# A change to a kernel

A Trainium2 kernel in raw Bass. Each change is traced through the code before it is run; then its result is given, and at the end why.

## The inputs

From the reference program:

~~~python
kernel_name = 'mk_conv_preact_d2_conv_nchw256_r2_dc9fe8'
~~~

The reference program's inputs, by name, type and shape:

~~~text
x: float32 [2, 128, 128, 128]
L0_conv_Wa: float32 [128, 128]
L0_conv_ba: float32 [128]
L0_conv_Wb: float32 [128, 128]
L0_conv_bb: float32 [128]
L0_conv_Wg: float32 [128, 128]
L0_conv_bg: float32 [128]
L0_conv_Wo: float32 [128, 128]
L0_conv_bo: float32 [128]
L1_conv_w_off: float32 [18, 128, 3, 3]
L1_conv_b_off: float32 [18]
L1_conv_w_def: float32 [128, 128, 3, 3]
~~~

## The kernel

This version passes the check below. Parts that the changes do not touch are left out, as marked.

~~~python
from contextlib import ExitStack
import concourse.bass as bass
from concourse import mybir
IMGS, CH, HH, WW = 2, 128, 128, 128
P = 128
GC = 4
GROUPS = IMGS * CH // GC
GPI = CH // GC
FG = GC * WW
TAPS, NOFF = 9, 18
REACH = 2
MARGIN = REACH + 1
BR, WC, UW = 8, 4, 64
# ... lines 14 to 22 left out
SRC_R, SRC_C = BR + 2 * MARGIN, WC + 2 * REACH
# ... lines 24 to 36 left out
EPS = 1e-5
TINY = 1e-30
# ... lines 39 to 49 left out
RAW_AT = 96
CONST_AT = RAW_AT + NOFF
# ... lines 52 to 54 left out
TROWS = 3
# ... lines 56 to 70 left out
PIXEL_SCALE, WEIGHT_TOP = 128.0, 8192.0
DEF, OFF = 0, 1
def wait(eng, sem, n):
    if isinstance(n, int) and n <= 0:
        return
    eng.wait_ge(sem, n)
# ... lines 77 to 85 left out
def preact_conv_kernel(nc, x, Wa, ba, Wb, bb, Wg, bg, Wo, bo, w_off, b_off, w_def,
                       ident_d, group_mask_d, select_d, select_all_d, coords_d, out):
    with ExitStack() as ctx:
        def sb(name, shape, dt=F32):
            return ctx.enter_context(nc.sbuf_tensor(name, shape, dt))
        def sem(name):
            return ctx.enter_context(nc.semaphore(name))
        x1_pad = nc.dram_tensor("x1_pad", [IMGS, CH, BLOCKS * RB, PADC], F32, kind="Internal").ap()
        hat_y = nc.dram_tensor("hat_y", [AHEAD, TROWS, SRC_R * COPIES, 2, CHUNK], F32,
                               kind="Internal").ap()
        hat_x = nc.dram_tensor("hat_x", [AHEAD, SRC_C, TROWS, 2, CHUNK], F32,
                               kind="Internal").ap()
        pairs = [ctx.enter_context(nc.psum_tensor(f"pair{i}", [P, 2, 512], F32)) for i in range(2)]
        bank = [pairs[0][:, 0], pairs[0][:, 1], pairs[1][:, 0], pairs[1][:, 1]]
        bank += [ctx.enter_context(nc.psum_tensor(f"bank{i}", [P, 512], F32))[:]
                 for i in range(4, 8)]
        XR, BATCH = 8, 4
        ident = sb("ident", [P, P])
        group_mask = sb("group_mask", [P, GPI])
        average = sb("average", [P, P])
# ... lines 106 to 125 left out
        w_top_all, w_scale, unscale = (sb(n, [P, 2]) for n in ("w_top_all", "w_scale", "unscale"))
        select = sb("select", [SUM_ROWS, 2, P], F16)
        BR2 = XR // BATCH
        XA = 6
        weights = sb("weights", [P, 2, 2 * TAPS, CW])
        xg = (weights[:, 1].rearrange("p k c -> p (k c)")[:, 0:XR * FG]
# ... lines 132 to 141 stand in the diff
                                  for n in ("samples_hi", "samples_lo"))
        xT_hi, xT_lo = (samples_lo[:].rearrange("p s k c -> p (s k c)")[:, i * FG:(i + 1) * FG]
                        for i in range(2))
# ... lines 145 to 150 stand in the diff
        hy_far, hx_far = (t.rearrange("p (k c) -> p k c", k=TAPS) for t in (hy_flat, hx_flat))
        x1g = (hy_flat[:, 0:BATCH * GC * PADC]
               .rearrange("p (s f w) -> p s f w", s=BATCH, f=GC))
# ... lines 154 to 156 left out
        mv1 = sb("mv1", [P, BR2, BATCH, 2])
        mv2 = sb("mv2", [P, GROUPS, 2])
        mg2 = sb("mg2", [P, GROUPS, 2])
        devs = sb("devs", [P, GROUPS])
        devs2 = sb("devs2", [P, GROUPS])
        vare2 = sb("vare2", [P, GROUPS])
        picked = sb("picked", [P, 2, IMGS, GPI])
        stats_c = sb("stats_c", [P, 2, IMGS])
        norm_c = sb("norm_c", [P, 2, IMGS])
        norm_band = sb("norm_band", [P, 2, IMGS, BPI])
        raw = sb("raw", [P, RING * RB, PADC])
        far_raw = raw[:, 0:SRC_R, :].rearrange("p r w -> p (r w)")
# ... lines 169 to 182 left out
        chosen = (zT_flat[:, (2 + TAPS) * P:(3 + TAPS) * P].bitcast(BF16)
# ... lines 184 to 194 left out
        bias_row, bias_rest = (y[0:1, 0, i * 2 * P:(i + 1) * 2 * P] for i in range(2))
# ... lines 196 to 212 left out
        in_f32 = sem("in_f32")
        in_off = sem("in_off")
        in_def = sem("in_def")
        const_set = sem("const_set")
        cleared = sem("cleared")
        in_select = sem("in_select")
        in_bias = sem("in_bias")
        bias_set = sem("bias_set")
# ... lines 221 to 223 left out
        rows_copied = sem("rows_copied")
        x_in = [sem(f"x_in{s}") for s in range(XR)]
        x1_out = [sem(f"x1_out{s}") for s in range(BATCH)]
# ... lines 227 to 240 stand in the diff
        xT_ready = sem("xT_ready")
        xT_hi_ready = sem("xT_hi_ready")
        xT_lo_ready = sem("xT_lo_ready")
# ... lines 244 to 284 left out
        scaling = sem("scaling")
# ... lines 286 to 303 left out
        def general(eng, band, per_band, at_start=None, before_image=None, before_band=None):
            eng.wait_ge(flags_ready, 2)
            needed = eng.value_load(any_flag[:], min_val=0, max_val=1)
            with eng.If(needed != 0):
                if at_start:
                    at_start()
                with eng.Fori(0, IMGS) as img:
# ... lines 311 to 326 left out
        def batch_ahead(g, s):
            if s % BATCH != 2:
                return None
            if isinstance(g, int):
                c = g // BATCH + 1
# ... lines 332 to 337 stand in the diff
            v = g + 1 - a
            na = (TGROUPS + 1) // 2
            return n * na + a, n * (TGROUPS - na) + v
# ... lines 341 to 370 left out
        def _(sp):
# ... lines 372 to 379 left out
            for dst, src in ((w_abg[:, 0], Wa), (w_abg[:, 1], Wb), (w_abg[:, 2], Wg), (w_o[:], Wo),
# ... lines 381 to 384 left out
                             (ident[:], ident_d), (group_mask[:], group_mask_d)):
                sp.dma_start(dst, src).then_inc(in_f32, 16)
# ... lines 387 to 390 left out
            sp.dma_start(bias_off[0:NOFF, :],
                         b_off.rearrange("(p a) -> p a", a=1)).then_inc(in_off, 16)
            sp.dma_start(parts[CONE:KROWS, :], coords_d).then_inc(in_off, 16)
# ... lines 394 to 396 left out
            sp.dma_start(ramps[CONST_AT:CONST_AT + 1, :], coords_d[0:1]).then_inc(in_select, 16)
            def load_ramp(row, of, columns, source):
                for h in range(2):
                    sp.dma_start(
                        ramps[row:row + 1, :].rearrange("p (w h r) -> p h w r", h=2, r=HR)
                        [:, h, columns],
                        coords_d[of:of + 1, :].rearrange("p (w h r) -> p w h r", h=2, r=HR)
                        [:, source, h],
                        allow_slow_non_contiguous=True).then_inc(in_select, 16)
            for i in range(BIAS_PARTS):
                sp.dma_start(ramps[BIAS_AT + i:BIAS_AT + i + 1, :],
                             coords_d[0:1]).then_inc(in_select, 16)
            load_ramp(CONST_AT + 1, 1, slice(0, UW), slice(0, UW))
            load_ramp(CONST_AT + 2, 2, slice(0, UW), slice(0, UW))
            for kx in range(1, RAMPS):
# ... lines 412 to 448 stand in the diff
                             .rearrange("g r f w -> (g r) f w"),
                             x1g[:, s % BATCH]).then_inc(x1_out[s % BATCH], 16)
            def group(g, s):
                if isinstance(g, int) and g == 5:
                    sp.wait_ge(select_set, SELECT_STEPS - 2)
                    sp.dma_start(chosen[RAW_AT:RAW_AT + NOFF], chosen[0:NOFF]
                                 ).then_inc(in_select, 16)
                if isinstance(g, int) and g == GROUPS - XR:
                    sp.wait_ge(bias_set, BIAS_STEPS)
# ... lines 458 to 460 left out
                                     ).then_inc(bias_placed, 16)
                if not isinstance(g, int) or g + XR < GROUPS:
# ... lines 463 to 468 stand in the diff
                sp.wait_ge(x1_out[s], 16 * GROUPS // BATCH)
            sp.wait_ge(pad_out, 16 * 3 * IMGS)
            def load_block(block):
                if block >= IMGS * BLOCKS:
# ... lines 473 to 484 left out
            def spread_hats(n):
                sp.wait_ge(*hats_landed(n))
                for i in range(PIECES):
                    h, g = divmod(i, TROWS)
                    wait(sp, weights_ready, PIECES * (n - 1) + i + 1)
                    top = g + h * HR
                    rows, columns = (slice(top * SRC_C, (top + NEAR_R) * SRC_C),
                                     slice(i * CHUNK, (i + 1) * CHUNK))
                    sp.dma_start(
# ... lines 494 to 496 left out
                        .broadcast_to([COPIES * NEAR_R, SRC_C // COPIES, CHUNK])
                    ).then_inc(hat_in[i], 16)
                    sp.dma_start(
                        hx_flat[rows, columns],
                        hat_x[n % AHEAD, :, g, h].rearrange("(b a) c -> b a c", b=1)
                        .broadcast_to([NEAR_R, SRC_C, CHUNK])).then_inc(hat_in[i], 16)
            def store_hats(n):
                sp.wait_ge(hats_ready, n + 1)
                for h in range(2):
                    columns = slice(h * HALF, (h + 1) * HALF)
                    for copy in range(COPIES):
                        sp.dma_start(
                            hat_y[n % AHEAD].rearrange("g (r o) h c -> (g r) o h c", o=COPIES)
                            [:, copy, h].rearrange("a (k c) -> a k c", k=TROWS),
                            hats[0:Y_ROWS, 0, columns]).then_inc(hat_out[n % AHEAD], 16)
                    sp.dma_start(
                        hat_x[n % AHEAD].rearrange("r g h c -> (r g) h c")
                        [:, h].rearrange("a (k c) -> a k c", k=TROWS),
# ... lines 515 to 522 left out
            for n in range(BANDS + 2):
                if n >= 2 and n % SIDES == 1:
                    store_y(n - 2)
                for block in range(IMGS * BLOCKS):
# ... lines 527 to 538 left out
            def far_band_io(img, b, side, n):
                at = MARGIN + side * UW
                sp.dma_start(far_raw, x1_pad[bass.ds(img, 1), :, bass.ds(b * BR, SRC_R), :]
# ... lines 542 to 559 left out
        def _(pe):
            pe.wait_ge(const_set, 2)
            def spread_rows():
                pe.wait_ge(in_f32, 160)
                nc.tensor.matmul(bank[B_B][:, 0:P], ones_row[:], row_b[:], start=True, stop=True)
                nc.tensor.matmul(bank[B_B][:, P:2 * P], ones_row[:], row_o[:], start=True,
# ... lines 566 to 579 stand in the diff
                    pe.wait_ge(x_in[s], 16 * (g // XR + 1))
                else:
                    pe.wait_ge(x_in[s], (g - s) * (16 // XR) + 16)
                for f in range(GC):
                    mm = nc.tensor.transpose(bank[B_T][:, f * P:(f + 1) * P],
                                             xg[:, s, f * WW:(f + 1) * WW], ident[:])
                mm.then_inc(x_turned, 1)
            def gate(g):
                wait(pe, gated_ready, g + 1)
                wait(pe, x1_ready, g)
                for f in range(GC):
                    mm = nc.tensor.matmul(bank[B_O][:, f * P:(f + 1) * P],
# ... lines 592 to 597 stand in the diff
            pe.wait_ge(abg, 2)
            for j in range(3):
                mm = nc.tensor.transpose(bank[B_W][0:1, j * P:(j + 1) * P], abg_most[:, j:j + 1],
                                         ident[:])
# ... lines 602 to 604 left out
            nc.tensor.matmul(bank[B_W][:, 0:3], ones_row[:], abg_top[:], start=True,
                             stop=True).then_inc(abg, 1)
            pe.wait_ge(abg, ABG_STEPS)
            def group(g, s):
                known = isinstance(g, int)
# ... lines 610 to 615 left out
                ahead = batch_ahead(g, s)
                if ahead:
                    mean_sum(*ahead)
                if not known or g + 1 < GROUPS:
# ... lines 620 to 647 left out
                if known and g == 4:
                    pe.wait_ge(scaling, 4)
                    for j in (DEF, OFF):
                        mm = nc.tensor.transpose(bank[B_W][0:1, j * P:(j + 1) * P],
                                                 w_most[:, j:j + 1], ident[:])
                    mm.then_inc(scaling, 1)
                elif known and g == 6:
                    pe.wait_ge(scaling, 6)
                    nc.tensor.matmul(bank[B_W][:, 0:2], ones_row[:], w_top[:], start=True,
                                     stop=True).then_inc(scaling, 1)
            over(pe, XR, XR, GROUPS, XR, group)
            gate(GROUPS - 1)
            pe.wait_ge(mv2_ready, GROUPS)
# ... lines 661 to 720 left out
            def convolve_offsets(left):
                q = 4
                for k in range(TAPS):
                    ky, kx = k // 3, k % 3
# ... lines 725 to 733 left out
            def convolve_offset_parts(n):
                q = 4
                for i in range(3 * TAPS):
# ... lines 737 to 740 left out
                    ky, kx = k // 3, k % 3
# ... lines 742 to 752 left out
            pe.wait_ge(scaling, W_STEPS)
            bands(pe, {"c": conv, "Q": locate, "s": sample, "T": turn_windows, "O": offsets})
            pe.wait_ge(far_step, 1)
            nc.tensor.transpose(bank[B_OFF][0:BANDS, 0:P], farthest[:],
                                ident[:]).then_inc(far_step, 1)
            pe.wait_ge(far_step, 3)
            nc.tensor.transpose(bank[B_OFF][0:1, 0:BANDS], far_band[:],
                                ident[0:BANDS, 0:BANDS]).then_inc(far_step, 1)
            def far_band_products(img, b, side, n):
# ... lines 762 to 766 left out
                with pe.Fori(0, HH) as h:
                    row = n * HH + h
                    pe.wait_ge(g_row_ready, row + 2)
                    nc.tensor.transpose(bank[B_CONV][:, 0:P], row_z,
                                        ident[:]).then_inc(g_row_turned, 1)
# ... lines 772 to 793 left out
        def _(act):
            act.wait_ge(const_set, 3)
            nc.scalar.activation(sigmoid_of[:], minus_half[:, 0:1], ACT.Sigmoid)
            act.wait_ge(in_f32, 160)
            def norm_x(g, s):
                wait(act, x_turned, g + 1)
                if isinstance(g, int):
                    act.wait_ge(nb_ready, g // BATCH + 1)
                else:
                    act.wait_ge(nb_ready, (g - s) // BATCH + s // BATCH + 1)
                wait(act, xT_lo_ready, g)
                nc.scalar.activation(xT[:], bank[B_T], ACT.Identity,
                                     bias=nbias[:, s // BATCH, s % BATCH:s % BATCH + 1],
                                     scale=rstd[:, s // BATCH, s % BATCH:s % BATCH + 1]
                                     ).then_inc(xT_ready, 1)
            def high_x(g):
# ... lines 810 to 821 stand in the diff
                                     scale=abg_unscale[:, 0:1]).then_inc(aT_ready, 1)
                if ahead:
                    high_x(g + 1)
# ... lines 825 to 828 left out
            over(act, XR, XR, GROUPS, XR, group)
            def make_z(n, u, half):
                block = first_block(n)
                first = block % RING * RB
                whole = min(SRC_R, RING * RB - first)
                rows, at = (slice(0, whole), first) if half == 0 else (slice(whole, SRC_R), 0)
                if half == 0:
                    for needed in range(block, block + -(-SRC_R // RB)):
# ... lines 837 to 841 left out
                patches = bass.AP(tensor=first_row.tensor, offset=first_row.offset,
                                  ap=[first_row.ap[0], [WC, WINDOWS],
                                      [PADC, rows.stop - rows.start], [1, SRC_C]])
# ... lines 845 to 848 left out
                if rows.stop == SRC_R:
                    done.then_inc(z_ready, 1)
            def cast_z(n, u, half):
# ... lines 852 to 857 left out
                for needed in range(block, block + -(-(SRC_R - REACH) // RB)):
# ... lines 859 to 907 left out
            act.wait_ge(scaling, W_STEPS)
# ... lines 909 to 912 left out
        def _(dve):
            nc.vector.memset(average[:], 1.0 / P).then_inc(const_set, 1)
            nc.vector.memset(ones_row[:], 1.0).then_inc(const_set, 1)
            nc.vector.memset(minus_half[:], -0.5).then_inc(const_set, 1)
            def row_stats(g, s):
                if isinstance(g, int):
                    dve.wait_ge(x_in[s], 16 * (g // XR + 1))
                else:
                    dve.wait_ge(x_in[s], (g - s) * (16 // XR) + 16)
# ... lines 922 to 949 stand in the diff
                wait(dve, xbo_ready, g + 1)
                r = s % BATCH
                if isinstance(g, int):
# ... lines 953 to 956 left out
                nc.vector.tensor_tensor(
                    h, bank[B_O].rearrange("p (f w) -> p f w", f=GC),
                    x_bo[:, s % 2, :].rearrange("p (f w) -> p f w", f=GC),
                    ALU.add).then_inc(x1_ready, 1)
# ... lines 961 to 970 left out
            def largest_abg():
                dve.wait_ge(in_f32, 160)
                nc.vector.scalar_tensor_tensor(out=w_abg_work[:], in0=w_abg[:], scalar=-1.0,
                                               in1=w_abg[:], op0=ALU.mult,
# ... lines 975 to 978 left out
            def scale_abg():
                dve.wait_ge(abg, 3)
                nc.vector.tensor_reduce(
                    abg_top[:], bank[B_W][0:1, 0:3 * P].rearrange("p (j c) -> p j c", j=3),
                    AX.X, ALU.max).then_inc(abg, 1)
                dve.wait_ge(abg, 5)
                nc.vector.tensor_scalar(abg_top_all[:], bank[B_W][:, 0:3], TINY, None,
                                        ALU.max).then_inc(abg, 1)
                dve.wait_ge(abg, 7)
                nc.vector.tensor_scalar(abg_unscale[:], abg_top_all[:],
                                        1 / (PIXEL_SCALE * WEIGHT_TOP), None, ALU.mult)
                for j in range(3):
                    ins = nc.vector.tensor_scalar(w_abg_work[:, j], w_abg[:, j],
                                                  abg_scale[:, j:j + 1], WEIGHT_TOP, ALU.mult,
                                                  ALU.mult)
# ... lines 994 to 997 left out
                nc.vector.tensor_tensor(w_abg_lo[:], w_abg_work[:], w_abg_hi[:],
                                        ALU.subtract).then_inc(abg, 1)
            def scale_weights(g):
                if g == 2:
                    dve.wait_ge(in_def, 32)
                    dve.wait_ge(in_off, IN_OFF)
                    for j in (DEF, OFF):
                        nc.vector.scalar_tensor_tensor(
                            out=w_work[j], in0=w_flat[j], scalar=-1.0, in1=w_flat[j],
                            op0=ALU.mult, op1=ALU.max).then_inc(scaling, 1)
                elif g == 3:
                    dve.wait_ge(scaling, 2)
                    for j in (DEF, OFF):
                        nc.vector.tensor_reduce(w_most[:, j:j + 1], w_work[j], AX.X,
                                                ALU.max).then_inc(scaling, 1)
                elif g == 4:
                    dve.wait_ge(select_set, 2)
                    for t in range(TROWS):
                        at = t * TROWS * SRC_R
                        nc.vector.tensor_copy(
                            chosen[0:RAW_AT, 0, at:at + TROWS * SRC_R]
                            .rearrange("p (o k) -> p o k", k=TROWS),
                            select_all[0:RAW_AT, :, 0:SRC_R]
                            .rearrange("p (g k d) o -> p g d o k", g=TROWS, d=2)[:, t, 0])
                    nc.vector.tensor_copy(
                        chosen[0:RAW_AT, 1, 0:SRC_C * TAPS].rearrange("p (o k) -> p o k", k=TAPS),
                        select_all[0:RAW_AT, :, 0:SRC_C]
                        .rearrange("p (k d) o -> p d o k", d=2)[:, 1]).then_inc(select_set, 2)
                    for q in range(0, RAW_AT, 32):
                        nc.vector.tensor_copy(chosen[q:q + 32, 1, RAW_AT:RAW_AT + NOFF],
                                              ident[q:q + 32, q:q + NOFF]).then_inc(select_set, 1)
                elif g == 5:
                    dve.wait_ge(scaling, 5)
# ... lines 1031 to 1053 stand in the diff
                    dve.wait_ge(rows_spread, 1)
                    nc.vector.tensor_copy(all_b[:], bank[B_B][:, 0:P])
                    nc.vector.tensor_copy(all_o[:], bank[B_B][:, P:2 * P]
# ... lines 1057 to 1060 left out
            def group(g, s):
                known = isinstance(g, int)
                ahead = not known or g + XA < GROUPS
# ... lines 1064 to 1071 stand in the diff
                    out=bm[:].rearrange("p (f l) -> p f l", f=GC),
                    in0=bank[B_B].rearrange("p (f l) -> p f l", f=GC),
                    scalar=abg_unscale[:, 1:2],
                    in1=all_b[:].rearrange("p (f l) -> p f l", f=1).broadcast_to([P, GC, P]),
                    op0=ALU.mult, op1=ALU.add).then_inc(bm_ready, 1)
                if ahead:
                    row_stats(g + XA, t)
                if batch:
                    variance(*batch)
                if behind:
                    if ahead:
                        dve.wait_ge(bn_done, g + XA + 1)
                    add_x(g - 1, (s - 1) % XR)
                if ahead:
# ... lines 1086 to 1091 stand in the diff
                if behind:
# ... lines 1093 to 1100 stand in the diff
                        keep_x1_means(g - 1, (s - 1) % XR)
                if known:
                    scale_weights(g)
            over(dve, XR, XR, GROUPS, XR, group)
            last = (GROUPS - 1, (GROUPS - 1) % XR)
            add_x(*last)
            dve.wait_ge(bn2_done, GROUPS)
# ... lines 1108 to 1110 left out
            nc.vector.tensor_copy(mg2[:].rearrange("p g k -> p (g k)"),
                                  bank[B_ST][:, 0:2 * GROUPS]).then_inc(final, 1)
            dve.wait_ge(final, 2)
            nc.vector.tensor_tensor(devs[:], mv2[:, :, 0], mg2[:, :, 0],
                                    ALU.subtract).then_inc(final, 1)
            dve.wait_ge(final, 3)
            nc.vector.tensor_tensor(devs2[:], devs[:], devs[:], ALU.mult).then_inc(final, 1)
            dve.wait_ge(final, 5)
            nc.vector.scalar_tensor_tensor(
                out=vare2[:], in0=bank[B_ST][:, 2 * GROUPS:3 * GROUPS], scalar=EPS,
                in1=mg2[:, :, 1], op0=ALU.add, op1=ALU.add).then_inc(final, 1)
            dve.wait_ge(final, 6)
            for j, per_group in enumerate((vare2[:], mg2[:, :, 0])):
                nc.vector.tensor_tensor(
                    picked[:, j], per_group.rearrange("p (b g) -> p b g", b=IMGS),
                    group_mask[:].rearrange("p (b g) -> p b g", b=1)
                    .broadcast_to([P, IMGS, GPI]), ALU.mult).then_inc(final, 1)
            dve.wait_ge(final, 8)
            for j in range(2):
                nc.vector.tensor_reduce(stats_c[:, j, :], picked[:, j], AX.X,
                                        ALU.add).then_inc(final, 1)
            dve.wait_ge(final, 11)
            nc.vector.scalar_tensor_tensor(
                out=norm_c[:, 1, :], in0=stats_c[:, 1, :], scalar=-1.0, in1=norm_c[:, 0, :],
                op0=ALU.mult, op1=ALU.mult).then_inc(final, 1)
            dve.wait_ge(final, 12)
            for j in range(2):
                nc.vector.tensor_scalar(
                    norm_band[:, j],
                    norm_c[:, j, :].rearrange("p (b n) -> p b n", n=1)
                    .broadcast_to([P, IMGS, BPI]), PIXEL_SCALE, None, ALU.mult).then_inc(final, 1)
            dve.wait_ge(pad_out, 16 * 3 * IMGS)
            nc.vector.memset(hx_flat, 0.0).then_inc(hats_cleared, 1)
            for r in range(BATCH):
                dve.wait_ge(x1_out[r], 16 * GROUPS // BATCH)
            nc.vector.memset(hy_flat, 0.0).then_inc(hats_cleared, 1)
            def split_offsets(n, u, _):
                dve.wait_ge(off_far, n + 1)
                wait(dve, off_split, n)
                nc.vector.scalar_tensor_tensor(
                    out=offs_sum[0:SUMS, :], in0=bank[B_OFF][0:SUMS, :],
                    scalar=unscale[0:SUMS, OFF:OFF + 1], in1=offs_far[0:SUMS, :],
                    op0=ALU.mult, op1=ALU.add).then_inc(off_summed, 1)
# ... lines 1154 to 1164 left out
            def copy_samples_lo(n, u, p):
# ... lines 1166 to 1169 left out
                nc.vector.scalar_tensor_tensor(
                    out=samples_lo[:, u, :, c0:c1], in0=sampled_step(n, p),
                    scalar=1.0, in1=samples_hi[:, u, :, c0:c1],
                    op0=ALU.mult, op1=ALU.subtract).then_inc(lows_ready, 1)
            def split_z(n, u, half):
# ... lines 1175 to 1177 left out
                nc.vector.tensor_tensor(z_lo[:], z_near[:], z_hi[:],
                                        ALU.subtract).then_inc(z_lo_ready, 1)
# ... lines 1180 to 1210 left out
            dve.wait_ge(scaling, W_STEPS)
# ... lines 1212 to 1231 left out
            def next_row(img, b):
                dve.wait_ge(band_row_set, img + b + 1)
                nc.vector.tensor_scalar(band_row[:], band_row[:], float(BR), None,
                                        ALU.add).then_inc(band_row_set, 1)
                dve.wait_ge(band_row_set, img + b + 2)
                after_wait(dve)
            def far_band_weights(img, b, side, n):
# ... lines 1239 to 1268 left out
                with dve.Fori(0, HH) as h:
# ... lines 1270 to 1278 left out
                    for k in range(TAPS):
# ... lines 1280 to 1291 left out
                        nc.vector.tensor_tensor(far_weights, far_hats[:, 0, :],
                                                far_hats[:, 1, :],
                                                ALU.mult).then_inc(g_weights_ready, 1)
                        dve.wait_ge(g_sampled, row * TAPS + k + 1)
                        nc.vector.tensor_tensor(samples[:, k, :], bank[B_S[0]],
                                                samples[:, k, :], ALU.add).then_inc(g_added, 1)
# ... lines 1298 to 1301 left out
                nc.vector.tensor_tensor(
# ... lines 1303 to 1305 left out
                    ALU.add).then_inc(g_y_ready, 1)
# ... lines 1307 to 1314 left out
        def _(pool):
# ... lines 1316 to 1318 left out
            nc.gpsimd.memset(chosen, 0.0).then_inc(select_set, 1)
            nc.gpsimd.memset(ramps[:], 0.0).then_inc(select_set, 1)
            nc.gpsimd.memset(pad_rows, BELOW_ALL).then_inc(pad_set, 1)
            nc.gpsimd.memset(farthest[:], 0.0)
            nc.gpsimd.memset(woff[:], 0.0)
            nc.gpsimd.memset(bias_row, 0.0).then_inc(bias_set, 1)
            nc.gpsimd.memset(x1g, BELOW_ALL).then_inc(cleared, 1)
            pool.wait_ge(const_set, 3)
            def inverse_root(c, s):
                pool.wait_ge(vare_ready, c + 1)
                nc.gpsimd.tensor_tensor(rstd[:, s], vare[:, s], minus_half[:, 0:BATCH],
                                        ALU.pow).then_inc(rstd_ready, 1)
            inverse_root(0, 0)
# ... lines 1332 to 1335 left out
            def low_x(g):
                wait(pool, xT_hi_ready, g + 1)
                nc.gpsimd.tensor_tensor(xT_lo[:], xT[:], xT_hi[:],
                                        ALU.subtract).then_inc(xT_lo_ready, 1)
            low_x(0)
            def split_bias(step):
                if step == 0:
                    pool.wait_ge(in_bias, 16)
                    of = bias_row[:, P + RAW_AT:P + CONST_AT]
                    nc.gpsimd.tensor_copy(
                        bias_row[:, 0:Y_ROWS].rearrange("p (g o k) -> p g o k", g=TROWS, k=TROWS),
                        of.rearrange("p (g k d o) -> p g d o k", g=TROWS, k=TROWS, o=1)[:, :, 0]
                        .broadcast_to([1, TROWS, SRC_R, TROWS])).then_inc(bias_set, 1)
                    nc.gpsimd.tensor_copy(
                        bias_row[:, P:P + X_ROWS].rearrange("p (o k) -> p o k", k=TAPS),
                        of.rearrange("p (k d o) -> p d o k", d=2, o=1)[:, 1]
                        .broadcast_to([1, SRC_C, TAPS])).then_inc(bias_set, 1)
                pool.wait_ge(bias_set, step + 3)
                left = bias_row if step < 2 else bias_rest
                if step % 2 == 0:
                    nc.gpsimd.tensor_copy(bias_parts[:, step // 2], left).then_inc(bias_set, 1)
                else:
                    nc.gpsimd.tensor_tensor(bias_rest, left, bias_parts[:, step // 2],
                                            ALU.subtract).then_inc(bias_set, 1)
# ... lines 1360 to 1365 stand in the diff
                    pool.wait_ge(x_in[s], (g - s) * (16 // XR) + 16)
                wait(pool, x1_ready, g - 1)
                nc.gpsimd.tensor_tensor(
                    x_bo[:, s % 2, :].rearrange("p (f w) -> p f w", f=GC),
# ... lines 1370 to 1377 stand in the diff
                if step == 0:
                    pool.wait_ge(scaling, 8)
                    nc.gpsimd.tensor_tensor(w_scale[:], w_top_all[:], minus_one[:, 0:2],
                                            ALU.pow).then_inc(scaling, 1)
                elif step == 1:
                    pool.wait_ge(scaling, 9)
                    for j in (DEF, OFF):
                        nc.gpsimd.tensor_scalar(
                            w_work[j], w_flat[j], w_scale[:, j:j + 1], WEIGHT_TOP,
                            ALU.mult, ALU.mult).then_inc(scaling, 1)
                elif step == 2:
                    pool.wait_ge(scaling, 11)
                    for j in (DEF, OFF):
                        nc.gpsimd.tensor_copy(w_his[j], w_split[j]).then_inc(scaling, 1)
                elif step == 3:
                    pool.wait_ge(scaling, 13)
                    for j in (DEF, OFF):
                        nc.gpsimd.tensor_tensor(w_los[j], w_split[j], w_his[j],
                                                ALU.subtract).then_inc(scaling, 1)
                    nc.gpsimd.tensor_scalar(
                        unscale[:], w_top_all[:], 1 / (PIXEL_SCALE * WEIGHT_TOP), None,
                        ALU.mult).then_inc(scaling, 1)
            over(pool, XR, XR, GROUPS, XR, group)
            pool.wait_ge(final, 10)
            nc.gpsimd.tensor_tensor(norm_c[:, 0, :], stats_c[:, 0, :], minus_half[:, 0:IMGS],
                                    ALU.pow).then_inc(final, 1)
            for kx in range(3):
                for c0, c1 in ((0, kx * HR), (kx * HR + HALF, CW)):
                    if c0 < c1:
                        nc.gpsimd.memset(by_column_tap(weights)[0:WPIX, :, :, kx, c0:c1],
                                         0.0).then_inc(edges_set, 1)
            def weigh(n, u, i):
# ... lines 1410 to 1416 left out
                first = weights[0:WPIX, u, i * TROWS, :]
                to = bass.AP(tensor=first.tensor, offset=first.offset,
                             ap=[first.ap[0], [CW + HR, TROWS], [1, HALF]])
                nc.gpsimd.tensor_tensor(to, hy_all[0:WPIX, i * TROWS:(i + 1) * TROWS, :],
                                        hx_all[0:WPIX, i * TROWS:(i + 1) * TROWS, :],
                                        ALU.mult).then_inc(weights_ready, 1)
            def low_offsets(n, u, _):
# ... lines 1424 to 1429 left out
                nc.gpsimd.tensor_tensor(offs_parts[64:64 + SUMS, :], offs_sum[0:SUMS, :],
                                        offs_parts[0:SUMS, :], ALU.subtract).then_inc(off_split, 1)
# ... lines 1432 to 1474 left out
~~~

## The check

Each version is built for the chip and then run in the instruction-level simulator with its race detector on. The run must end, and the outputs must be finite and agree with the reference within bounds. A version can fail by a data race, a semaphore race, a deadlock, NaN or inf, wrong values, a read of memory that it has not written, or a refusal by the build. The simulator fills memory that was never written with NaN and refuses most reads of bytes that still belong to an earlier tile.

## Change 1, to the kernel above

~~~diff
--- before.py
+++ after.py
@@ -132,10 +132,8 @@
               .rearrange("p (s c) -> p s c", s=XR))
         st6 = sb("st6", [P, XR, 6])
         mv = sb("mv", [P, BR2, BATCH, 2])
-        mg = sb("mg", [P, BR2, BATCH, 2])
-        spread = sb("spread", [P, BR2, BATCH])
-        dev, dev2, vare, rstd, nbias = (sb(n, [P, BR2, BATCH])
-                                        for n in ("dev", "dev2", "vare", "rstd", "nbias"))
+        dev2, vare, rstd, nbias = (sb(n, [P, BR2, BATCH])
+                                   for n in ("dev2", "vare", "rstd", "nbias"))
         z = sb("z", [P, 2, WINDOWS, SRC_R, SRC_C])
         ramps = z[:, 0].rearrange("p w r c -> p (w r c)")[:, 0:BW // 2].bitcast(BF16)
         samples_hi, samples_lo = (sb(n, [P, 2, 2 * TAPS, CW], F16)
@@ -145,6 +143,7 @@
         unused = samples_hi[:].rearrange("p s k c -> p (s k c)")[:, 0:16 * FG].bitcast(F32)
         x_bo = unused[:, 0:2 * FG].rearrange("p (s c) -> p s c", s=2)
         w_abg_work = unused[:, 7 * FG:7 * FG + 3 * P].rearrange("p (j c) -> p j c", j=3)
+        centring = unused[:, 7 * FG + 3 * P:8 * FG]
         xT, aT, gT, bm, gated = (unused[:, i * FG:(i + 1) * FG] for i in range(2, 7))
         hy_all, hx_all = (sb(n, [P, 2 * TAPS, HALF]) for n in ("hy_all", "hx_all"))
         hy_flat, hx_flat = (t[:].rearrange("p k c -> p (k c)") for t in (hy_all, hx_all))
@@ -227,14 +226,12 @@
         pad_set = sem("pad_set")
         pad_out = sem("pad_out")
         bn_done = sem("bn_done")
+        centring_set = sem("centring_set")
         mv_ready = sem("mv_ready")
         mean_summed = sem("mean_summed")
-        mg_ready = sem("mg_ready")
-        dev_ready = sem("dev_ready")
         dev2_ready = sem("dev2_ready")
         var_summed = sem("var_summed")
         vare_ready = sem("vare_ready")
-        spread_ready = sem("spread_ready")
         rstd_ready = sem("rstd_ready")
         nb_ready = sem("nb_ready")
         x_turned = sem("x_turned")
@@ -332,6 +329,9 @@
                 return (c, c % BR2) if c < GROUPS // BATCH else None
             return ((g - s) // BATCH + s // BATCH + 1, (s // BATCH + 1) % BR2)
         B_T, B_A, B_B, B_G, B_AB, B_O, B_ST, B_W = range(8)
+        sums = bank[B_ST][:, 0:2 * BATCH].rearrange("p (g k) -> p g k", k=2)
+        means, variances = sums[:, :, 0], sums[:, :, 1]
+        devs_of = bank[B_ST][:, 2 * BATCH:3 * BATCH]
         B_OFF, B_CONV, B_ZT, B_S = 0, 2, 3, (4, 5, 6, 7)
         def zT_copied(n, g):
             a = sum(1 for h in range(g + 1) if h % 2 == 0)
@@ -412,37 +412,49 @@
                 load_ramp(CONST_AT + 2 + kx, 2, slice(0, UW - kx), slice(kx, UW))
                 load_ramp(CONST_AT + 2 + kx, 2, slice(UW - kx, UW), slice(UW % WC, UW % WC + kx))
             own = (select_d.rearrange("p (g k) (c r) -> p g c r k", g=TROWS, r=SRC_R))
-            sp.dma_start(chosen[CONST_AT + 1:CONST_AT + 2, 0, 0:SRC_R * TAPS],
-                         coords_d[0:1, 0:SRC_R * TAPS]).then_inc(in_select, 16)
-            for g in range(TROWS):
+            across = chosen[:, 1, 0:SRC_C * TAPS].rearrange("p (c k) -> p c k", k=TROWS)
+            def load_own(g):
                 at = g * TROWS * SRC_R
                 sp.dma_start(
                     chosen[CONST_AT:CONST_AT + 1, 0, at:at + TROWS * SRC_R]
                     .rearrange("p (o k) -> p o k", k=TROWS),
                     own[OWN:OWN + 1, g, 0:1].rearrange("p c r k -> p (c r) k"),
                     allow_slow_non_contiguous=True).then_inc(in_select, 16)
-            across = chosen[:, 1, 0:SRC_C * TAPS].rearrange("p (c k) -> p c k", k=TROWS)
-            for kx in range(TROWS):
+            def load_across(kx):
                 row = CONST_AT + 2 + kx
                 sp.dma_start(across[row:row + 1, :, kx:kx + 1],
                              coords_d[0:1, 0:SRC_C * TROWS].rearrange("p (c k) -> p c k", k=1),
                              allow_slow_non_contiguous=True).then_inc(in_select, 16)
-            for k in range(TAPS):
+            def load_tap(k):
                 sp.dma_start(
                     chosen[CONST_AT:CONST_AT + 1, 1, 0:SRC_C * TAPS]
                     .rearrange("p (c k) -> p c k", k=TAPS)[:, :, k:k + 1],
                     own[AXIS_ROWS + OWN:AXIS_ROWS + OWN + 1, 0, :, 0, 0:1],
                     allow_slow_non_contiguous=True).then_inc(in_select, 16)
-            sp.wait_ge(bias_set, 1)
-            sp.dma_start(bias_row[:, P + RAW_AT:P + CONST_AT],
-                         b_off.rearrange("(p a) -> p a", p=1)).then_inc(in_bias, 16)
-            sp.wait_ge(pad_set, 1)
-            for b in range(IMGS):
+            def load_bias():
+                sp.wait_ge(bias_set, 1)
+                sp.dma_start(bias_row[:, P + RAW_AT:P + CONST_AT],
+                             b_off.rearrange("(p a) -> p a", p=1)).then_inc(in_bias, 16)
+            def pad_image(b):
+                sp.wait_ge(pad_set, 1)
                 for r in (0, PADR - MARGIN):
                     sp.dma_start(x1_pad[b, :, r:r + MARGIN, :].rearrange("c r w -> c (r w)"),
                                  pad_rows).then_inc(pad_out, 16)
                 sp.dma_start(x1_pad[b, :, PADR:, :].rearrange("c r w -> c (r w)"),
                              pad_rows[:, 0:(BLOCKS * RB - PADR) * PADC]).then_inc(pad_out, 16)
+            def constants(g):
+                if g == 0:
+                    load_bias()
+                    sp.dma_start(chosen[CONST_AT + 1:CONST_AT + 2, 0, 0:SRC_R * TAPS],
+                                 coords_d[0:1, 0:SRC_R * TAPS]).then_inc(in_select, 16)
+                if g < TROWS:
+                    load_own(g)
+                    load_across(g)
+                    for k in range(g * TROWS, (g + 1) * TROWS):
+                        load_tap(k)
+                for b in range(IMGS):
+                    if g == TROWS + b:
+                        pad_image(b)
             def store_x1(g, s):
                 wait(sp, x1_ready, g + 1)
                 sp.dma_start(x1_groups[bass.ds(g, 1), MARGIN:MARGIN + HH]
@@ -463,6 +475,8 @@
                     load_x(g + XR, s)
                 if not isinstance(g, int) or g > 0:
                     store_x1(g - 1, (s - 1) % XR)
+                if isinstance(g, int):
+                    constants(g)
             over(sp, XR, XR, GROUPS, XR, group)
             store_x1(GROUPS - 1, (GROUPS - 1) % XR)
             for s in range(BATCH):
@@ -566,14 +580,14 @@
                                  stop=True).then_inc(rows_spread, 1)
             def mean_sum(c, s):
                 wait(pe, mv_ready, BATCH * (c + 1))
-                wait(pe, vare_ready, c)
-                nc.tensor.matmul(bank[B_ST][:, 0:2 * BATCH], average[:],
-                                 mv[:, s].rearrange("p g k -> p (g k)"), start=True,
-                                 stop=True).then_inc(mean_summed, 1)
+                wait(pe, nb_ready, c)
+                nc.tensor.matmul(devs_of, centring, mv[:, s, :, 0], start=True, stop=True)
+                nc.tensor.matmul(sums, average[:], mv[:, s], start=True,
+                                 stop=False).then_inc(mean_summed, 1)
             def var_sum(c, s):
                 wait(pe, dev2_ready, c + 1)
-                nc.tensor.matmul(bank[B_ST][:, 2 * BATCH:3 * BATCH], average[:], dev2[:, s],
-                                 start=True, stop=True).then_inc(var_summed, 1)
+                nc.tensor.matmul(variances, average[:], dev2[:, s], start=False,
+                                 stop=True).then_inc(var_summed, 1)
             def turn(g, s):
                 wait(pe, xT_ready, g)
                 if isinstance(g, int):
@@ -592,6 +606,7 @@
                                           gated[:, f * P:(f + 1) * P], w_o[:],
                                           start=True, stop=True)
                 mm.then_inc(o_done, 1)
+            pe.wait_ge(centring_set, 1)
             mean_sum(0, 0)
             var_sum(0, 0)
             spread_rows()
@@ -810,12 +825,18 @@
                 wait(act, xT_ready, g + 1)
                 wait(act, g_done, g)
                 nc.scalar.copy(xT_hi[:], xT[:]).then_inc(xT_hi_ready, 1)
+            def square_deviations(c, s):
+                act.wait_ge(mean_summed, c + 1)
+                nc.scalar.activation(dev2[:, s], devs_of, ACT.Square).then_inc(dev2_ready, 1)
+            square_deviations(0, 0)
             norm_x(0, 0)
             high_x(0)
             def group(g, s):
                 ahead = not isinstance(g, int) or g + 1 < GROUPS
                 if ahead:
                     norm_x(g + 1, (s + 1) % XR)
+                if batch_ahead(g, s):
+                    square_deviations(*batch_ahead(g, s))
                 act.wait_ge(a_done, g + 1)
                 wait(act, ab_done, g)
                 nc.scalar.activation(aT[:], bank[B_A], ACT.Identity, bias=bias_a[:],
@@ -922,28 +943,14 @@
                 nc.vector.bn_stats(st6[:, s, :], xg[:, s, :]).then_inc(bn_done, 1)
             def row_means(g, s):
                 nc.vector.bn_aggr(mv[:, s // BATCH, s % BATCH, :], st6[:, s, :]).then_inc(mv_ready, 1)
-            def deviations(c, s):
-                dve.wait_ge(mean_summed, c + 1)
-                nc.vector.tensor_copy(mg[:, s].rearrange("p g k -> p (g k)"),
-                                      bank[B_ST][:, 0:2 * BATCH]).then_inc(mg_ready, 1)
-                dve.wait_ge(mg_ready, c + 1)
-                nc.vector.tensor_tensor(dev[:, s], mv[:, s, :, 0], mg[:, s, :, 0],
-                                        ALU.subtract).then_inc(dev_ready, 1)
-                dve.wait_ge(dev_ready, c + 1)
-                nc.vector.tensor_tensor(dev2[:, s], dev[:, s], dev[:, s],
-                                        ALU.mult).then_inc(dev2_ready, 1)
             def variance(c, s):
                 dve.wait_ge(var_summed, c + 1)
-                nc.vector.scalar_tensor_tensor(
-                    out=spread[:, s], in0=bank[B_ST][:, 2 * BATCH:3 * BATCH], scalar=EPS,
-                    in1=mg[:, s, :, 1], op0=ALU.add, op1=ALU.add).then_inc(spread_ready, 1)
-                dve.wait_ge(spread_ready, c + 1)
-                nc.vector.tensor_scalar(vare[:, s], spread[:, s], PIXEL_SCALE ** -2, None,
+                nc.vector.tensor_scalar(vare[:, s], variances, EPS, PIXEL_SCALE ** -2, ALU.add,
                                         ALU.mult).then_inc(vare_ready, 1)
             def norm_bias(c, s):
                 dve.wait_ge(rstd_ready, c + 1)
                 nc.vector.scalar_tensor_tensor(
-                    out=nbias[:, s], in0=mg[:, s, :, 0], scalar=-1.0,
+                    out=nbias[:, s], in0=means, scalar=-1.0,
                     in1=rstd[:, s], op0=ALU.mult, op1=ALU.mult).then_inc(nb_ready, 1)
             def add_x(g, s):
                 dve.wait_ge(o_done, g + 1)
@@ -1031,23 +1038,28 @@
                     nc.vector.tensor_reduce(
                         w_top[:], bank[B_W][0:1, 0:2 * P].rearrange("p (j c) -> p j c", j=2),
                         AX.X, ALU.max).then_inc(scaling, 1)
-                elif g == 6:
+                elif g == 7:
+                    dve.wait_ge(scaling, 7)
+                    nc.vector.tensor_scalar(w_top_all[:], bank[B_W][:, 0:2], TINY, None,
+                                            ALU.max).then_inc(scaling, 1)
+                elif g == GROUPS - 4:
                     dve.wait_ge(in_select, IN_SELECT + 16)
                     nc.vector.tensor_copy(select[0:BIAS_AT], chosen[0:BIAS_AT])
                     nc.vector.memset(offs_parts[:], 0.0).then_inc(select_set, 1)
-                elif g == 7:
+                elif g == GROUPS - 3:
                     dve.wait_ge(select_set, SELECT_STEPS - 1)
                     nc.vector.tensor_copy(offs_parts[RAW_AT:SUM_ROWS, :],
                                           ramps[RAW_AT:SUM_ROWS, :]).then_inc(select_set, 1)
-                    dve.wait_ge(scaling, 7)
-                    nc.vector.tensor_scalar(w_top_all[:], bank[B_W][:, 0:2], TINY, None,
-                                            ALU.max).then_inc(scaling, 1)
             for g in range(XA):
                 row_stats(g, g)
                 dve.wait_ge(bn_done, g + 1)
                 row_means(g, g)
+                if g == 0:
+                    dve.wait_ge(in_f32, 160)
+                    dve.wait_ge(const_set, 1)
+                    nc.vector.tensor_tensor(centring, ident[:], average[:],
+                                            ALU.subtract).then_inc(centring_set, 1)
                 if g == BATCH - 1:
-                    deviations(0, 0)
                     variance(0, 0)
                     largest_abg()
                     norm_bias(0, 0)
@@ -1064,8 +1076,6 @@
                 t = (s + XA) % XR
                 behind = not known or g > 0
                 batch = batch_ahead(g, s)
-                if batch:
-                    deviations(*batch)
                 dve.wait_ge(b_done, g + 1)
                 wait(dve, ab_done, g)
                 nc.vector.scalar_tensor_tensor(
@@ -1086,6 +1096,8 @@
                     if not behind:
                         dve.wait_ge(bn_done, g + XA + 1)
                     row_means(g + XA, t)
+                if batch:
+                    norm_bias(*batch)
                 dve.wait_ge(ab_done, g + 1)
                 dve.wait_ge(gT_ready, g + 1)
                 wait(dve, o_done, g)
@@ -1093,8 +1105,6 @@
                     dve.wait_ge(bn2_done, g)
                 nc.vector.tensor_tensor(gated[:], bank[B_AB], gT[:],
                                         ALU.mult).then_inc(gated_ready, 1)
-                if batch:
-                    norm_bias(*batch)
                 if behind:
                     x1_means(g - 1, (s - 1) % XR)
                     if s % BATCH == 0:
@@ -1360,6 +1370,8 @@
             def group(g, s):
                 if not isinstance(g, int) or g + 1 < GROUPS:
                     low_x(g + 1)
+                if batch_ahead(g, s):
+                    inverse_root(*batch_ahead(g, s))
                 if isinstance(g, int):
                     pool.wait_ge(x_in[s], 16 * (g // XR + 1))
                 else:
@@ -1370,8 +1382,6 @@
                     xg[:, s, :].rearrange("p (f w) -> p f w", f=GC),
                     all_o[:].rearrange("p (f l) -> p f l", f=1).broadcast_to([P, GC, P]),
                     ALU.add).then_inc(xbo_ready, 1)
-                if batch_ahead(g, s):
-                    inverse_root(*batch_ahead(g, s))
                 if isinstance(g, int) and XR - BIAS_SPLITS <= g < XR:
                     split_bias(g - (XR - BIAS_SPLITS))
                 step = g - (GROUPS - XR) if isinstance(g, int) else None
~~~

### Trace

1. The hunks in order.
- H1: SBUF tensors `mg`, `spread`, `dev` removed.
- H2: `centring = unused[:, 7*FG+3*P:8*FG]`, an fp32 view inside `samples_hi`.
- H3: semaphore `centring_set` added; `mg_ready`, `dev_ready`, `spread_ready` removed.
- H4: views in `bank[B_ST]`: `sums` columns 0..7, `means` even, `variances` odd, `devs_of` columns 8..11.
- H5/H6: SP constant loads (`in_select`, `in_bias`, `pad_out`) move into `constants(g)`, g = 0..4.
- H7: `mean_sum` becomes two matmuls and waits on `nb_ready`; `var_sum` accumulates with `start=False`.
- H8: PE waits `centring_set >= 1`.
- H9: ACT `square_deviations` reads `devs_of`, writes `dev2`.
- H10: DVE `deviations` removed; `variance` and `norm_bias` read PSUM.
- H11: select copies move to g = 60, 61; `centring` built at g == 0.
- H12: `norm_bias` moves ahead of the `ab_done` wait.
- H13: POOL `inverse_root` moves ahead of the `x_bo` add.

2. `centring`. FG = 512, so columns 3968..4095 of a view holding 16·512 fp16 = 4096 fp32: a [128,128] block, directly after `w_abg_work` (3584..3967). DVE writes it after `in_f32 >= 160` (covers `ident`) and `const_set >= 1`. Can another increment meet that wait? `const_set` is incremented by three DVE memsets on one in-order queue, the first being `average`. PE already waits on the intermediate value 2 of it. PE reads `centring` after `centring_set >= 1`. `samples_hi` is reused only in the band phase, as for the neighbouring views.

3. Written-bits in `B_ST`. The Trainium skill, "PSUM — Partial Sum Buffer", states that a first matmul clears the bits of the whole bank but leaves the data, and that a later one adds where the bit is set. Matmul 1 writes columns 8..11 with start. Matmul 2 (`start=True`) clears the bits, writes 0..7 and sets their bits; columns 8..11 keep their data. `var_sum` adds onto columns 1, 3, 5, 7. Does another start land in the bank in between? `spread_rows` uses `B_B`, the scaling uses `B_W`. Nothing printed does. Is ACT's read of `devs_of` while the `sums` group is open a fault? The same page says that hardware allows a synchronised read in mid-group, the matmul that writes `devs_of` has its own `stop=True`, and ACT waits on `mean_summed`, which the second matmul increments; matmuls complete in program order per that page.

4. Arithmetic. `centring` = I − 1/P is symmetric, so `centring.T @ mean` = mean − average(mean), the old `dev`. `variances` = avg(var) + avg(dev²); then (· + EPS)·PIXEL_SCALE⁻² equals the old `spread` times the same factor. `nbias` = −mean·rstd, unchanged. `variance` and `norm_bias` on DVE each have one PSUM tensor input, which is legal.

5. Bank chain for batch c. PE writes, `mean_summed` = c+1; ACT reads, `dev2_ready` = c+1; PE `var_sum`, `var_summed` = c+1; DVE `variance`, `vare_ready`; POOL, `rstd_ready`; DVE `norm_bias` reads `means`, `nb_ready` = c+1; PE `mean_sum(c+1)` waits `nb_ready >= c+1`. Every access to the bank is serial. c = 0: the wait on 0 is skipped. c = 15 at g = 58 waits 15; `nb_ready` ends at 16. The final PE use of `B_ST` follows `mv2_ready >= 64`, raised by DVE long after `norm_bias(15)`.

6. Removed waits. `mv[:, s]` was read by DVE and PE; now by PE only. `row_means(g+6)` for group 8 overwrites slot 0 at g = 2, after `variance(1)` waited `var_summed >= 2`, later than `mean_sum(0)`. In general group 4(c+1)+4 is written at g = 4c+2, after `var_summed >= c+2`. Groups 9..11 follow later still. `dev2[:, s]` is overwritten at c+2 after `mean_summed >= c+3`, which follows `var_sum(c)` on PE. `rstd` and `nbias` slot c%2: batch c is written at g = 4c−2; the last reader is `norm_x(4c−5)`, in ACT group 4c−6. ACT's `square_deviations(c)` comes later and the chain of step 5 carries it to POOL and DVE.

7. Deadlock at g = 2. PE `mean_sum(1)` needs `mv_ready >= 8`: `row_means(7)` in DVE group 1, and `nb_ready >= 1` from the prologue. ACT runs `norm_x(3)` first, which needs `x_turned >= 4`, so PE must issue `turn(3)` before `var_sum(1)`. In PE's group, line 619 `if not known or g + 1 < GROUPS:` follows `mean_sum` directly; the place of `var_sum` is in lines 620..647, left out. `norm_x(3)` also needs `xT_lo_ready >= 3`, from `low_x(2)` in POOL group 1. DVE waits `b_done >= 3` before `variance(1)`, which the passing code also did after `var_sum`'s inputs. POOL: `low_x(3)` needs `high_x(3)`, which needs `g_done >= 3` and ACT past `aT(2)`; then `inverse_root(1)` needs `vare_ready >= 2` from DVE group 2, which precedes `add_x(1)`. `add_x(1)` needs `xbo_ready >= 2`, given in POOL group 1. DVE `norm_bias(1)` then waits `rstd_ready >= 2`, which needs `high_x(3)` and so `g_done >= 3`. Does PE's G product of group 2 depend on DVE's `gated(2)`? `gated(2)` reads `gT`, which comes from that product, so it cannot. `aT(2)` needs `ab_done >= 2` from group 1. No cycle appears in the printed lines.

8. SP order. `constants(0)` waits `bias_set >= 1`, `pad_image` waits `pad_set >= 1`; both come from early POOL memsets without waits. `split_bias(0)` waits `in_bias >= 16`, issued in SP group 0. The `chosen` loads formerly followed the ramp loads; the wait on the POOL memsets is in lines 394..396, left out, and still precedes them. New overlap: SP loads rows CONST_AT = 114..118 of `chosen` at g = 0..2, and DVE at g == 4 writes rows 0..95: disjoint partitions. The SP copy at g == 5 writes `chosen[96:114]` and reads rows 0..17: disjoint from 114 and above.

9. `in_select` count. The number of DMAs is unchanged: 1 + 3 + 3 + 9 moved, plus the g == 5 copy, so `IN_SELECT + 16` is still the full total and only all completions meet it. `pad_out` total 16·3·2 = 96 is unchanged; its waits are for the total.

10. `select_set` and `scaling`. POOL 2, DVE g == 4 adds 2 + 3 = 7; SP waits `SELECT_STEPS − 2`; then 8 at g = 60 and 9 at g = 61, consistent with SELECT_STEPS = 9. Are 60 and 61 Python ints? POOL's `g - (GROUPS - XR)` steps and SP's `g == GROUPS - XR` indicate the last 8 groups are. `scaling` at g == 7 keeps its order 7 → 8. Could the later copies collide with aliases? `ramps` lies in `z`, `chosen` in `zT_flat`, both used by the band phase. SP at g == 56 places bias after `bias_set`; its target is in lines 458..460, left out. DVE's copy covers `select[0:BIAS_AT]` only. The definition of `offs_parts` is left out.

11. Weighing. No fault follows from the printed lines. The riskiest new access is the `start=False` matmul onto strided `variances` after ACT's mid-group read; `wait(pe, dev2_ready, c + 1)` orders it and the second matmul's write leaves the bits set. Next is reuse of the bank, closed by `wait(pe, nb_ready, c)`. The remaining risk is in unseen lines around `var_sum` and the g == 56 DMA. The forecast is a pass.

Verdict before the run: it passes the check (chance of passing: 70 in 100).

### Result

The version passed the check. It also gave the right result on a Trainium2 chip.

## Why change 1 passed

A near version failed with a data race:

~~~text
PsumBankConflict: PSUM bank conflict (core 0): Activation READ(bank6) and the earlier PE WRITE(bank6) both use PSUM bank 6, partitions 0-31, and nothing orders them: the earlier instruction is PE instruction #2 and engine Activation is only synchronized with PE instructions through #1.
Prior Instruction I-2417 :  PE Matmult out=[dt.float32@bank6_set:[[512, 128], [1, 8]]] in=[dt.float32@mv_set:[[16, 128], [1, 8]], dt.float32@average_set:[[128, 128], [1, 128]]] start_tensor_calc=True stop_tensor_calc=False tile_size=(128, 128) tile_position=(0, 0) 
[cut]
~~~

From that version to this one:

~~~diff
--- before.py
+++ after.py
@@ -582,7 +582,7 @@
                 wait(pe, mv_ready, BATCH * (c + 1))
                 wait(pe, nb_ready, c)
-                nc.tensor.matmul(devs_of, centring, mv[:, s, :, 0], start=True,
-                                 stop=True).then_inc(mean_summed, 1)
-                nc.tensor.matmul(sums, average[:], mv[:, s], start=True, stop=False)
+                nc.tensor.matmul(devs_of, centring, mv[:, s, :, 0], start=True, stop=True)
+                nc.tensor.matmul(sums, average[:], mv[:, s], start=True,
+                                 stop=False).then_inc(mean_summed, 1)
             def var_sum(c, s):
                 wait(pe, dev2_ready, c + 1)
~~~

The place most likely to break is `bank[B_ST]` (`B_ST` = 6, the message's `bank6`). `mean_sum` writes it twice, `devs_of` in columns 8..11 and then `sums` in columns 0..7, and ACT's `square_deviations` reads `devs_of` after `act.wait_ge(mean_summed, c + 1)`.

The rule comes from the Trainium skill, "PSUM — Partial Sum Buffer": a TensorE write and a ScalarE read in one bank and quadrant collide even on disjoint columns, and matmuls complete in program order. The message agrees.

The near version put `.then_inc(mean_summed, 1)` on the `devs_of` matmul. ACT was then synchronized with PE through #1 only. PE #2, I-2417, is the `sums` matmul: 8 columns, inputs `mv` and `average`, start true, stop false. It could still be writing bank 6 during the Activation read, likely `square_deviations(0, 0)`; the message is cut before naming it.

The passing version has `stop=False).then_inc(mean_summed, 1)` on the `sums` matmul, so the wait covers both writes. The next PE write, `var_sum`, stands behind `wait(pe, dev2_ready, c + 1)`, and the next batch behind `wait(pe, nb_ready, c)`. The `devs_of` matmul comes first, so the last `start=True` is that of `sums`, whose bits stay set for the `start=False` add onto `variances`.

The trace in hindsight. Step 3 decided it: ACT waits on `mean_summed`, "which the second matmul increments", and matmuls complete in order. Step 5 closed the rest of the bank chain. In step 10, "adds 2 + 3 = 7" is miswritten, since DVE adds 5 at g == 4 and 7 is the total with POOL's 2. Step 11 ranked the `start=False` matmul as riskiest, while the near version failed on ACT's read against the `sums` write.

Several steps rested on left-out lines: step 5 (where `mv2_ready` is raised), step 7 (the place of `var_sum`), step 8 (the wait before the `chosen` loads, memsets "without waits") and step 10 (`SELECT_STEPS` = 9 inferred, `offs_parts`, the g == 56 DMA). The passing run settles these doubts: no deadlock, race or wrong value arose.

To carry over. When several matmuls write one PSUM bank and another engine reads part of it, check that the wait before the read covers the last matmul issued to that bank, for example through an increment on that matmul or on a later one, even if that matmul writes other columns.
